# A change to a kernel

A Trainium2 kernel in raw Bass. Each change is traced through the code before it is run; then its result is given, and at the end why.

## The inputs

From the reference program:

~~~python
kernel_name = 'mk_adj_preln_d4_adj_r2_e38b14'
~~~

The reference program's inputs, by name, type and shape:

~~~text
x: float32 [64, 128, 384]
adj: float32 [64, 128, 128]
L0_gnn_Wq: float32 [384, 384]
L0_gnn_Wk: float32 [384, 384]
L0_gnn_Wv: float32 [384, 384]
L0_gnn_bv: float32 [384]
L0_gnn_Wo: float32 [384, 384]
L0_gnn_bo: float32 [384]
L1_gnn_W_left: float32 [384, 384]
L1_gnn_b_left: float32 [384]
L1_gnn_W_self: float32 [384, 384]
L1_gnn_b_self: float32 [384]
L1_gnn_W_right: float32 [384, 384]
L1_gnn_b_right: float32 [384]
L1_gnn_gamma: float32 [384]
L1_gnn_beta: float32 [384]
L2_gnn_Wl: float32 [2, 384, 384]
L2_gnn_bl: float32 [2, 384]
L2_gnn_Ws: float32 [2, 384, 384]
L2_gnn_bs: float32 [2, 384]
L2_gnn_Wr: float32 [2, 384, 384]
L2_gnn_br: float32 [2, 384]
L2_gnn_ln_w: float32 [2, 384]
L2_gnn_ln_b: float32 [2, 384]
L3_gnn_Wq: float32 [384, 384]
L3_gnn_Wk: float32 [384, 384]
L3_gnn_Wv: float32 [384, 384]
L3_gnn_bv: float32 [384]
L3_gnn_Wo: float32 [384, 384]
L3_gnn_bo: float32 [384]
~~~

## The kernel

This version passes the check below. Parts that the changes do not touch are left out, as marked.

~~~python
from contextlib import ExitStack
import concourse.bass as bass
from concourse import mybir
F32 = mybir.dt.float32
F32R = mybir.dt.float32r
ALU = mybir.AluOpType
ACT = mybir.ActivationFunctionType
AX = mybir.AxisListType
GRAPHS, NODES, FEATURES, HEADS = 64, 128, 384, 12
HEAD = FEATURES // HEADS
CHUNKS = FEATURES // 128
PER_CHUNK = HEADS // CHUNKS
GROUP = 4
GROUPS = GRAPHS // GROUP
SCORES = HEADS
BANKS_PER_GROUP = GROUP * CHUNKS
SCALE = float(FEATURES) ** -0.5
EPS_IN, EPS_OUT, EPS_SUM = 1e-5, 1e-12, 1e-10
BIAS_TIMES = {"attention0": 2.0, "attention3": 1.0}
PASSES = ("attention0", "convolution1", "convolution2a", "convolution2b", "attention3")
WEIGHTS, VECTORS = 4, 5
def build(nc, x_in, adj_in, consts_in, weights_in, vectors_in, out):
    x1 = nc.dram_tensor("x_after_0", [GRAPHS, NODES, FEATURES], F32, kind="Internal").ap()
    x2 = nc.dram_tensor("x_after_1", [GRAPHS, NODES, FEATURES], F32, kind="Internal").ap()
    h2 = nc.dram_tensor("h_inside_2", [GRAPHS, NODES, FEATURES], F32, kind="Internal").ap()
    x3 = nc.dram_tensor("x_after_2", [GRAPHS, NODES, FEATURES], F32, kind="Internal").ap()
    source = (x_in, x1, x2, h2, x3)
    residual = (x_in, x1, None, x2, x3)
    target = (x1, x2, h2, x3, out)
    with ExitStack() as ctx:
        def sb(name, shape, dtype=F32):
            return ctx.enter_context(nc.sbuf_tensor(name, shape, dtype))
        def sem(name):
            return ctx.enter_context(nc.semaphore(name))
# ... lines 35 to 38 left out
        minus_half = sb("minus_half", [128, GROUP])
        weights = sb("weights", [128, WEIGHTS, CHUNKS, FEATURES])
        weights_high = sb("weights_high", [128, WEIGHTS, CHUNKS, FEATURES], F32R)
        weights_low = sb("weights_low", [128, WEIGHTS, CHUNKS, FEATURES], F32R)
        vectors = sb("vectors", [128, 2, VECTORS, FEATURES])
        xs = sb("xs", [128, GROUP, FEATURES])
# ... lines 45 to 47 left out
        hs = sb("hs", [128, GROUP, FEATURES])
        adj = sb("adj", [128, GROUP, NODES])
        stats = sb("stats", [128, GROUP, 6])
        moments = sb("moments", [128, GROUP, 2])
        var_eps = sb("var_eps", [128, GROUP])
        neg_mean = sb("neg_mean", [128, GROUP])
        rstd = sb("rstd", [128, GROUP])
# ... lines 55 to 59 left out
        kT = sb("kT", [128, CHUNKS, GROUP, PER_CHUNK, NODES])
        values = sb("values", [128, GROUP, HEADS, 128])
# ... lines 62 to 91 left out
        bank = [ctx.enter_context(nc.psum_tensor(f"bank{i}", [128, 512], F32)) for i in range(8)]
        proj_bank, score_bank, probsT_bank = bank[0:2], bank[2:4], bank[4:6]
# ... lines 94 to 107 stand in the diff
        v_made, v_kept = sem("v_made"), sem("v_kept")
        scores_made, scores_kept = sem("scores_made"), sem("scores_kept")
        max_found, abs_found, max_taken, exp_done = sem("max_found"), sem("abs_found"), sem("max_taken"), sem("exp_done")
        sums_found, sums_inverted, sums_guarded, probs_ready = sem("sums_found"), sem("sums_inverted"), sem("sums_guarded"), sem("probs_ready")
# ... lines 112 to 124 stand in the diff
        right_made, right_kept = sem("right_made"), sem("right_kept")
        own_made, own_copied, own_kept = sem("own_made"), sem("own_copied"), sem("own_kept")
        u_max_found, u_max_scaled, u_exp_done = sem("u_max_found"), sem("u_max_scaled"), sem("u_exp_done")
        e_adj_done, denom_done, denom_inverted = sem("e_adj_done"), sem("denom_done"), sem("denom_inverted")
        attn_done, diag_done, attnT_made, attnT_kept = (
            sem("attn_done"), sem("diag_done"), sem("attnT_made"), sem("attnT_kept"))
        mix_made, mix_kept = sem("mix_made"), sem("mix_kept")
        o_bn, o_mv, o_var, o_pow, o_rstd_done = (
            sem("o_bn"), sem("o_mv"), sem("o_var"), sem("o_pow"), sem("o_rstd_done"))
# ... lines 134 to 141 stand in the diff
            return vectors[:, p % 2, v, :]
# ... lines 143 to 145 left out
        def first_group(p):
            return GROUPS if PASSES[p] == "attention3" else 0 if p == 0 else GROUPS * (p - 1)
        def is_attention(p):
# ... lines 149 to 154 stand in the diff
            with eng.Fori(1, GROUPS - 1) as i:
                body(i + n0, i, False, False)
            body(n0 + GROUPS - 1, GROUPS - 1, False, True)
        block = ctx.enter_context(nc.Block())
        @block.sync
        def _(sp):
            def graphs(dram, i):
# ... lines 162 to 229 stand in the diff
                            store(i - 1, GROUP - 1, GROUP * n, True)
# ... lines 231 to 242 stand in the diff
                pe.matmul(to, left_high, right_high, start=c == 0, stop=False)
                pe.matmul(to, left_high, right_low, start=False, stop=False)
# ... lines 245 to 254 stand in the diff
                        pe.wait_ge(hT_kept, CHUNKS * n + 1)
                    for b in range(GROUP):
                        mm = pe.transpose(proj_bank[c % 2][:, b * 128:(b + 1) * 128],
                                          hs[:, b, c * 128:(c + 1) * 128], ident)
                    mm.then_inc(hT_made, 1)
                def project_chunk(n, w, m, to, made):
# ... lines 261 to 266 left out
                    mm.then_inc(made, 1)
# ... lines 268 to 334 left out
                def body(n, i, first, last):
                    scores(n, 0, 0)
                    scores(n, 0, 1)
                    if not first:
# ... lines 339 to 344 stand in the diff
                        transpose_probs(n - 1, 2, 2)
                    project_v(n, 1)
                    if not first:
# ... lines 348 to 375 left out
                    weigh_values(n, 1, 1)
# ... lines 377 to 382 stand in the diff
                        transpose_h(n + 1, 2, False)
# ... lines 384 to 398 left out
                        project_out(n, 3)
# ... lines 400 to 414 stand in the diff
                        mm = product(to[:, 0:FEATURES], gT_high[:, b % 2, c], gT_low[:, b % 2, c],
                                     weights_high[:, w, c], weights_low[:, w, c], c)
                    mm.then_inc(made, 1)
                def transpose_attn(n, b):
                    pe.wait_ge(attn_done, GROUP * n + b + 1)
                    pe.wait_ge(attnT_kept, GROUP * n + b)
# ... lines 421 to 427 stand in the diff
                    for c in range(CHUNKS):
                        mm = pe.transpose(gT_bank[:, c * 128:(c + 1) * 128], hs[:, b, c * 128:(c + 1) * 128], ident)
                    mm.then_inc(gT_made, 1)
# ... lines 431 to 437 left out
                def mix(n, b):
                    pe.wait_ge(mix_kept, GROUP * n + b)
                    pe.wait_ge(attnT_kept, GROUP * n + b + 1)
                    pe.wait_ge(left_kept, GROUP * n + b + 1)
                    pe.matmul(mix_bank[:, 0:FEATURES], attn_leftT[:], left[:], start=True, stop=False)
                    pe.wait_ge(right_kept, GROUP * n + b + 1)
                    pe.matmul(mix_bank[:, 0:FEATURES], attn_rightT[:], right[:], start=False, stop=True
                              ).then_inc(mix_made, 1)
                def body(n, i, first, last):
# ... lines 447 to 460 stand in the diff
                gram(n0, 0)
                groups_of(pe, p, body)
            pe.wait_ge(consts_loaded, 16)
            for p in range(len(PASSES)):
                (attention if is_attention(p) else convolution)(p)
# ... lines 466 to 480 stand in the diff
                    act.copy(flat(hT_high[:, c]), proj_bank[c % 2][:, :]).then_inc(hT_rounded, 1)
                def keep_q(n, m):
                    act.wait_ge(q_made, CHUNKS * n + m + 1)
                    act.mul(flat(qT[:, m]), proj_bank[(m + 1) % 2][:, :], SCALE).then_inc(q_kept, 1)
                def keep_k(n, m):
                    act.wait_ge(k_made, CHUNKS * n + m + 1)
                    for g in (0, 1):
                        ins = act.copy(kT[g * HEAD:(g + 1) * HEAD, m, :, g],
                                       proj_bank[m % 2][g * HEAD:(g + 1) * HEAD, :].rearrange("p (b n) -> p b n", b=GROUP))
                    ins.then_inc(k_kept_act, 1)
# ... lines 491 to 493 left out
                def keep_probsT(n, b, m):
                    t = CHUNKS * b + m
                    act.wait_ge(probsT_made, BANKS_PER_GROUP * n + t + 1)
                    act.copy(flat(probsT[:, m]), probsT_bank[t % 2][:, :]).then_inc(probsT_kept, 1)
                def round_headsT(n, b):
# ... lines 499 to 505 stand in the diff
                def keep_all_probsT(n, b):
# ... lines 507 to 512 stand in the diff
                    if not first:
                        round_headsT(n - 1, 2)
                    if not first:
# ... lines 516 to 518 left out
                    if not first:
                        keep_probsT(n - 1, 3, 2)
                    if not first:
# ... lines 522 to 536 stand in the diff
                            round_hT(n + 1, c)
# ... lines 538 to 546 left out
                    else:
# ... lines 548 to 551 left out
                        round_headsT(n, 2)
# ... lines 553 to 564 stand in the diff
            def convolution(p):
                def keep_gT(n, b):
                    act.wait_ge(gT_made, GROUP * n + b + 1)
                    act.copy(flat(gT[:, b % 2]), gT_bank[:, 0:FEATURES]).then_inc(gT_kept, 1)
                    act.copy(flat(gT_high[:, b % 2]), gT_bank[:, 0:FEATURES]).then_inc(gT_rounded, 1)
                def copy_own(n, b):
                    act.wait_ge(own_made, GROUP * n + b + 1)
                    act.wait_ge(mix_kept, GROUP * n + b)
                    act.copy(own[:], own_bank[:, 0:FEATURES]).then_inc(own_copied, 1)
                def exponentials(n, b):
# ... lines 575 to 577 left out
                    act.activation(e[:], u_bank[:, 0:128], ACT.Exp, bias=neg_max_scaled[:], scale=SCALE,
                                   accum_out=e_sum[:]).then_inc(u_exp_done, 1)
                def normalise_out(count, b):
                    act.wait_ge(o_rstd_done, count)
# ... lines 582 to 587 stand in the diff
                        if more:
                            keep_gT(n1, b1)
                        if b > 0 or not first:
                            normalise_out(GROUP * n + b, (b - 1) % GROUP)
# ... lines 592 to 628 stand in the diff
                        x_of = held_x[:, b - 2]
                    pool.tensor_tensor(res[:, b], x_of, vector(p, BO), ALU.add).then_inc(res_made, 1)
                def take_max(n, b):
                    pool.wait_ge(abs_found, GROUP * n + b + 1)
                    pool.tensor_tensor(probs[:, b], probs[:, b],
                                       row_max[:, b].unsqueeze(2).to_broadcast([128, HEADS, NODES]),
                                       ALU.subtract).then_inc(max_taken, 1)
                def normalise_probs(n, b):
                    pool.wait_ge(sums_guarded, GROUP * n + b + 1)
                    pool.tensor_tensor(probs[:, b], probs[:, b],
                                       inv_kept[:, b].unsqueeze(2).to_broadcast([128, HEADS, NODES]),
                                       ALU.mult).then_inc(probs_ready, 1)
                def body(n, i, first, last):
                    for b in (0, 1):
                        keep_residual(n, b, first)
                    if not first:
                        normalise_probs(n - 1, 3)
                    take_max(n, 0)
# ... lines 647 to 654 stand in the diff
                    take_max(n, 3)
# ... lines 656 to 666 stand in the diff
                def split_gT(n, b):
                    pool.wait_ge(gT_rounded, GROUP * n + b + 1)
                    pool.tensor_tensor(flat(gT_low[:, b % 2]), flat(gT[:, b % 2]), flat(gT_high[:, b % 2]).bitcast(F32),
                                       ALU.subtract).then_inc(gT_split, 1)
                def out_deviation(count, b):
                    pool.wait_ge(o_var, count)
                    pool.tensor_tensor(o_rstd[:, b % 2:b % 2 + 1], o_var_eps[:], minus_half[:, 0:1], ALU.pow
                                       ).then_inc(o_pow, 1)
                    pool.wait_ge(o_pow, count)
                    pool.tensor_tensor(o_shift[:, b % 2:b % 2 + 1], o_neg_mean[:], o_rstd[:, b % 2:b % 2 + 1],
                                       ALU.mult).then_inc(o_rstd_done, 1)
                def scale_and_shift(count):
                    pool.wait_ge(o_normed, count)
                    pool.tensor_tensor(normed[:], normed[:], vector(p, GAMMA), ALU.mult).then_inc(o_scaled, 1)
# ... lines 681 to 686 stand in the diff
                            out_deviation(GROUP * n + b, (b - 1) % GROUP)
                        if not (last and b == GROUP - 1):
                            split_gT(n1, b1)
# ... lines 690 to 707 stand in the diff
        @block.vector
        def _(dve):
# ... lines 710 to 733 stand in the diff
                def split_hT(n, c):
                    dve.wait_ge(hT_rounded, CHUNKS * n + c + 1)
                    dve.tensor_tensor(flat(hT_low[:, c]), proj_bank[c % 2][:, :], flat(hT_high[:, c]).bitcast(F32),
                                      ALU.subtract).then_inc(hT_kept, 1)
                def keep_k(n, m):
                    dve.wait_ge(k_made, CHUNKS * n + m + 1)
                    for g in (2, 3):
                        ins = dve.tensor_copy(kT[g * HEAD:(g + 1) * HEAD, m, :, g],
                                              proj_bank[m % 2][g * HEAD:(g + 1) * HEAD, :]
                                              .rearrange("p (b n) -> p b n", b=GROUP))
                    ins.then_inc(k_kept_dve, 1)
                def split_headsT(n, b):
                    dve.wait_ge(headsT_rounded, GROUP * n + b + 1)
                    dve.tensor_tensor(flat(headsT_low[:, b % 2]), headsT_bank[:, 0:FEATURES],
                                      flat(headsT_high[:, b % 2]).bitcast(F32), ALU.subtract).then_inc(headsT_kept, 1)
# ... lines 749 to 764 left out
                def find_max(n, b):
                    dve.wait_ge(scores_kept, BANKS_PER_GROUP * n + CHUNKS * b + CHUNKS)
                    dve.tensor_reduce(row_max[:, b], probs[:, b], AX.X, ALU.max).then_inc(max_found, 1)
# ... lines 768 to 783 left out
                def body(n, i, first, last):
# ... lines 785 to 806 left out
                    invert_sums(n, 1)
# ... lines 808 to 815 stand in the diff
                    find_max(n, 2)
                    add_bias(n, 3, 2)
                    find_abs(n, 2)
# ... lines 819 to 829 stand in the diff
                        for m in range(CHUNKS):
                            keep_k(n + 1, m)
                    else:
# ... lines 833 to 837 left out
                        split_headsT(n, 2)
# ... lines 839 to 848 stand in the diff
            def convolution(p):
                BL, BR, BS, GAMMA, BETA = range(5)
                n0 = first_group(p)
                residuals = 0 if p == 1 else -GROUPS
                def keep_side(n, b, to, bank_, v, made, kept):
                    dve.wait_ge(made, GROUP * n + b + 1)
                    dve.tensor_tensor(to[:], bank_[:, 0:FEATURES], vector(p, v), ALU.add).then_inc(kept, 1)
# ... lines 856 to 859 left out
                def find_max(n, b):
                    dve.wait_ge(u_made, GROUP * n + b + 1)
                    dve.tensor_reduce(neg_max[:], u_bank[:, 0:128], AX.X, ALU.max, negate=True).then_inc(u_max_found, 1)
                def attention_rows(n, b):
                    dve.wait_ge(c_adj_loaded[b], 16 * n + 16)
                    dve.wait_ge(u_exp_done, GROUP * n + b + 1)
                    dve.tensor_tensor_reduce(out=e_adj[:], in0=e[:], in1=adj[:, b], scale=1.0, scalar=0.0,
                                             op0=ALU.mult, op1=ALU.add, accum_out=e_adj_sum[:]).then_inc(e_adj_done, 1)
# ... lines 868 to 878 left out
                def mix_own(n, b):
# ... lines 880 to 891 left out
                    dve.tensor_scalar(o_var_eps[:], o_moments[:, 1:2], EPS_OUT, None, ALU.add).then_inc(o_var, 1)
                def keep_y(n, b, count):
                    dve.wait_ge(c_y_stored[b], 16 * n)
                    if residual[p] is not None:
                        dve.wait_ge(c_res_loaded[b], 16 * (n + residuals) + 16)
                    dve.wait_ge(o_shifted, count)
                    if residual[p] is not None:
                        dve.scalar_tensor_tensor(out=ys[:, b], in0=normed[:], scalar=0.0, in1=res[:, b],
                                                 op0=ALU.max, op1=ALU.add).then_inc(c_y_kept, 1)
# ... lines 901 to 914 stand in the diff
                        if b > 0:
                            keep_y(n, b - 1, GROUP * n + b)
                        elif not first:
                            keep_y(n - 1, GROUP - 1, GROUP * n)
# ... lines 919 to 932 stand in the diff
def kernel(x, adj, L0_gnn_Wq, L0_gnn_Wk, L0_gnn_Wv, L0_gnn_bv, L0_gnn_Wo, L0_gnn_bo, L1_gnn_W_left, L1_gnn_b_left,
# ... lines 934 to 947 left out
    weights = (
# ... lines 949 to 967 left out
~~~

## The check

Each version is built for the chip and then run in the instruction-level simulator with its race detector on. The run must end, and the outputs must be finite and agree with the reference within bounds. A version can fail by a data race, a semaphore race, a deadlock, NaN or inf, wrong values, a read of memory that it has not written, or a refusal by the build. The simulator fills memory that was never written with NaN and refuses most reads of bytes that still belong to an earlier tile.

## Change 1, to the kernel above

~~~diff
--- before.py
+++ after.py
@@ -94,14 +94,16 @@
         headsT_bank, y_bank = bank[6], bank[7]
         left_bank, right_bank, own_bank, attnT_bank, gT_bank, u_bank, mix_bank = bank[0:7]
         consts_loaded = sem("consts_loaded")
-        consts_set = sem("consts_set")
-        params_loaded = [sem(f"params_loaded{p}") for p in range(len(PASSES))]
+        keys_zeroed, values_zeroed = sem("keys_zeroed"), sem("values_zeroed")
+        weight_loaded = [sem(f"weight_loaded{w}") for w in range(WEIGHTS)]
+        vectors_loaded = [sem(f"vectors_loaded{p}") for p in range(len(PASSES))]
         pass_done = sem("pass_done")
         weights_rounded, weights_split = sem("weights_rounded"), sem("weights_split")
-        a_x_loaded, a_adj_loaded, x_held = sem("a_x_loaded"), sem("a_adj_loaded"), sem("x_held")
+        x_loaded, h_made = sem("x_loaded"), sem("h_made")
+        bn_done, mv_done, var_done, pow_done, rstd_done = (
+            sem("bn_done"), sem("mv_done"), sem("var_done"), sem("pow_done"), sem("rstd_done"))
+        a_adj_loaded, x_held = sem("a_adj_loaded"), sem("x_held")
         a_y_stored = [sem(f"a_y_stored{half}") for half in range(2)]
-        a_bn, a_mv, a_var, a_rstd = sem("a_bn"), sem("a_mv"), sem("a_var"), sem("a_rstd")
-        a_pow, a_h = sem("a_pow"), sem("a_h")
         hT_made, hT_rounded, hT_kept = sem("hT_made"), sem("hT_rounded"), sem("hT_kept")
         q_made, q_kept = sem("q_made"), sem("q_kept")
         k_made, k_kept_act, k_kept_dve = sem("k_made"), sem("k_kept_act"), sem("k_kept_dve")
@@ -112,13 +114,10 @@
         probsT_made, probsT_kept = sem("probsT_made"), sem("probsT_kept")
         headsT_made, headsT_rounded, headsT_kept = sem("headsT_made"), sem("headsT_rounded"), sem("headsT_kept")
         y_made, a_y_kept, res_made = sem("y_made"), sem("a_y_kept"), sem("res_made")
-        c_x_loaded = sem("c_x_loaded")
         c_h_loaded = [sem(f"c_h_loaded{b}") for b in range(GROUP)]
         c_adj_loaded = [sem(f"c_adj_loaded{b}") for b in range(GROUP)]
         c_res_loaded = [sem(f"c_res_loaded{b}") for b in range(GROUP)]
         c_y_stored = [sem(f"c_y_stored{b}") for b in range(GROUP)]
-        c_bn, c_mv, c_var, c_rstd = sem("c_bn"), sem("c_mv"), sem("c_var"), sem("c_rstd")
-        c_pow, c_h = sem("c_pow"), sem("c_h")
         gT_made, gT_kept, gT_rounded = sem("gT_made"), sem("gT_kept"), sem("gT_rounded")
         gT_split, u_made = sem("gT_split"), sem("u_made")
         left_made, left_kept = sem("left_made"), sem("left_kept")
@@ -134,8 +133,10 @@
         o_normed, o_scaled, o_shifted, c_y_kept = (
             sem("o_normed"), sem("o_scaled"), sem("o_shifted"), sem("c_y_kept"))
         matrices = [len(ms) for ms in weights_in]
-        def params(p):
-            return 16 * (len(weights_in[p]) + len(vectors_in[p]))
+        def loads_of_weight(p, w):
+            return 16 * sum(1 for count in matrices[:p + 1] if w < count)
+        def splits_of_weight(p, w):
+            return sum(matrices[:p]) + w + 1
         def flat(ap):
             return ap.rearrange("p a b -> p (a b)")
         def vector(p, v):
@@ -149,6 +150,13 @@
             return PASSES[p].startswith("attention")
         def normalises(p):
             return PASSES[p] != "convolution2b"
+        def normalised(p, n):
+            return n - first_group(p) + GROUPS * sum(1 for q in range(p) if normalises(q))
+        def next_normalised(p, n, last):
+            if not last:
+                return normalised(p, n + 1) if normalises(p) else None
+            more = p + 1 < len(PASSES) and normalises(p + 1)
+            return normalised(p + 1, first_group(p + 1)) if more else None
         def groups_of(eng, p, body):
             n0 = first_group(p)
             body(n0, 0, True, False)
@@ -162,68 +170,88 @@
                 return dram[bass.ts(i, GROUP)].rearrange("b n d -> n b d")
             def graph(dram, i, b):
                 return dram[bass.ds(i * GROUP + b, 1)].rearrange("b n d -> (b n) d")
-            def load_params(p):
-                for w, m in enumerate(weights_in[p]):
-                    sp.dma_start(weights[:, w], m.rearrange("(c k) n -> k c n", k=128)
-                                 ).then_inc(params_loaded[p], 16)
+            def load_weight(p, w):
+                sp.dma_start(weights[:, w], weights_in[p][w].rearrange("(c k) n -> k c n", k=128)
+                             ).then_inc(weight_loaded[w], 16)
+            def load_vectors(p):
                 for v, vec in enumerate(vectors_in[p]):
-                    sp.dma_start(vector(p, v), vec.partition_broadcast(128)).then_inc(params_loaded[p], 16)
-            def attention(p):
-                n0 = first_group(p)
-                sp.dma_start(xs[:], graphs(source[p], 0)).then_inc(a_x_loaded, 16)
-                sp.dma_start(adj[:], graphs(adj_in, 0)).then_inc(a_adj_loaded, 16)
-                if p == 0:
-                    load_params(0)
+                    sp.dma_start(vector(p, v), vec.partition_broadcast(128)).then_inc(vectors_loaded[p], 16)
+            def load_next_params(p):
                 if p + 1 < len(PASSES):
                     sp.wait_ge(weights_split, sum(matrices[:p + 1]))
-                    load_params(p + 1)
+                    for w in range(matrices[p + 1]):
+                        load_weight(p + 1, w)
+                    load_vectors(p + 1)
+            def wait_stored(p, groups):
+                stored = a_y_stored if is_attention(p) else c_y_stored
+                for s in stored:
+                    sp.wait_ge(s, 16 * (first_group(p) + groups))
+            def load_x(p, i, last):
+                if last:
+                    wait_stored(p, 1)
+                    sp.dma_start(xs[:], graphs(source[p + 1], 0)).then_inc(x_loaded, 16)
+                else:
+                    sp.dma_start(xs[:], graphs(source[p], i + 1)).then_inc(x_loaded, 16)
+            def load_adj(i):
+                sp.dma_start(adj[:], graphs(adj_in, i)).then_inc(a_adj_loaded, 16)
+            def load_adj_of_graph(i, b):
+                sp.dma_start(adj[:, b], graph(adj_in, i, b)).then_inc(c_adj_loaded[b], 16)
+            def attention(p):
+                load_next_params(p)
+                if p > 0:
+                    wait_stored(p - 1, GROUPS)
                 pairs = target[p].rearrange("(i h b) n d -> h n i b d", h=2, b=2)
                 def store(n, i, half):
                     sp.wait_ge(a_y_kept, GROUP * n + 2 * half + 2)
                     sp.dma_start(pairs[half, :, i], ys[:, 2 * half:2 * half + 2]).then_inc(a_y_stored[half], 16)
                 def body(n, i, first, last):
+                    if next_normalised(p, n, last) is not None:
+                        sp.wait_ge(x_held, 2 * n + 2)
+                        load_x(p, i, last)
+                    if not first:
+                        store(n - 1, i - 1, 1)
+                    if not last or p + 1 < len(PASSES):
+                        sp.wait_ge(scores_kept, BANKS_PER_GROUP * n + BANKS_PER_GROUP)
                     if not last:
-                        sp.wait_ge(x_held, 2 * n + 2)
-                        sp.dma_start(xs[:], graphs(source[p], i + 1)).then_inc(a_x_loaded, 16)
-                    if not first:
-                        store(n - 1, i - 1, 1)
-                    if not last:
-                        sp.wait_ge(scores_kept, BANKS_PER_GROUP * n + BANKS_PER_GROUP)
-                        sp.dma_start(adj[:], graphs(adj_in, i + 1)).then_inc(a_adj_loaded, 16)
+                        load_adj(i + 1)
+                    elif p + 1 < len(PASSES):
+                        for b in range(GROUP):
+                            load_adj_of_graph(0, b)
                     store(n, i, 0)
                     if last:
                         store(n, i, 1)
                 groups_of(sp, p, body)
-                for half in range(2):
-                    sp.wait_ge(a_y_stored[half], 16 * (n0 + GROUPS))
             def convolution(p):
-                n0 = first_group(p)
-                if normalises(p):
-                    sp.dma_start(xs[:], graphs(source[p], 0)).then_inc(c_x_loaded, 16)
-                for b in range(GROUP):
-                    if not normalises(p):
-                        sp.dma_start(hs[:, b], graph(source[p], 0, b)).then_inc(c_h_loaded[b], 16)
-                    sp.dma_start(adj[:, b], graph(adj_in, 0, b)).then_inc(c_adj_loaded[b], 16)
-                    if residual[p] is not None:
+                if residual[p] is not None:
+                    for b in range(GROUP):
                         sp.dma_start(res[:, b], graph(residual[p], 0, b)).then_inc(c_res_loaded[b], 16)
-                sp.wait_ge(weights_split, sum(matrices[:p + 1]))
-                load_params(p + 1)
+                load_next_params(p)
+                wait_stored(p - 1, GROUPS)
                 def store(i, b, count, more):
                     sp.wait_ge(c_y_kept, count)
                     sp.dma_start(graph(target[p], i, b), ys[:, b]).then_inc(c_y_stored[b], 16)
                     if more and residual[p] is not None:
                         sp.dma_start(res[:, b], graph(residual[p], i + 1, b)).then_inc(c_res_loaded[b], 16)
                 def body(n, i, first, last):
-                    if not last and normalises(p):
-                        sp.wait_ge(c_h, GROUP * n + GROUP)
-                        sp.dma_start(xs[:], graphs(source[p], i + 1)).then_inc(c_x_loaded, 16)
+                    following = next_normalised(p, n, last)
+                    if following is not None:
+                        sp.wait_ge(h_made, GROUP * following)
+                        load_x(p, i, last)
                     for b in range(GROUP):
+                        sp.wait_ge(e_adj_done, GROUP * n + b + 1)
                         if not last:
-                            sp.wait_ge(e_adj_done, GROUP * n + b + 1)
-                            sp.dma_start(adj[:, b], graph(adj_in, i + 1, b)).then_inc(c_adj_loaded[b], 16)
+                            load_adj_of_graph(i + 1, b)
+                        elif not is_attention(p + 1):
+                            load_adj_of_graph(0, b)
+                        elif b == GROUP - 1:
+                            load_adj(0)
                         if not last and not normalises(p):
                             sp.wait_ge(gT_made, GROUP * n + b + 1)
                             sp.dma_start(hs[:, b], graph(source[p], i + 1, b)).then_inc(c_h_loaded[b], 16)
+                        if last and not normalises(p + 1):
+                            sp.wait_ge(gT_made, GROUP * n + b + 1)
+                            sp.wait_ge(c_y_stored[b], 16 * (first_group(p) + 1))
+                            sp.dma_start(hs[:, b], graph(source[p + 1], 0, b)).then_inc(c_h_loaded[b], 16)
                         if b > 0:
                             store(i, b - 1, GROUP * n + b, not last)
                         elif not first:
@@ -231,12 +259,17 @@
                     if last:
                         store(i, GROUP - 1, GROUP * n + GROUP, False)
                 groups_of(sp, p, body)
-                for b in range(GROUP):
-                    sp.wait_ge(c_y_stored[b], 16 * (n0 + GROUPS))
+            sp.dma_start(xs[:], graphs(x_in, 0)).then_inc(x_loaded, 16)
             sp.dma_start(consts[:], consts_in).then_inc(consts_loaded, 16)
+            for w in range(matrices[0]):
+                load_weight(0, w)
+                if w == 1:
+                    load_adj(0)
+            load_vectors(0)
             for p in range(len(PASSES)):
                 (attention if is_attention(p) else convolution)(p)
                 finish_pass(sp, p)
+            wait_stored(len(PASSES) - 1, GROUPS)
         @block.tensor
         def _(pe):
             def product(to, left_high, left_low, right_high, right_low, c):
@@ -245,10 +278,9 @@
                 return pe.matmul(to, left_low, right_high, start=False, stop=c == CHUNKS - 1)
             def attention(p):
                 WQ, WK, WV, WO = range(4)
-                pe.wait_ge(weights_split, sum(matrices[:p + 1]))
                 def transpose_h(n, c, first):
                     if c == 0:
-                        pe.wait_ge(a_h, GROUP * n + GROUP)
+                        pe.wait_ge(h_made, GROUP * normalised(p, n) + GROUP)
                     if c < 2 and not first:
                         pe.wait_ge(v_kept, GROUP * n - GROUP + 3 + c)
                     if c == 2:
@@ -339,6 +371,8 @@
                         transpose_probs(n - 1, 2, 0)
                         transpose_probs(n - 1, 2, 1)
                     scores(n, 0, 2)
+                    if first:
+                        pe.wait_ge(weights_split, splits_of_weight(p, WV))
                     project_v(n, 0)
                     if not first:
                         weigh_values(n - 1, 2, 0)
@@ -377,6 +411,8 @@
                     if not last:
                         transpose_h(n + 1, 0, False)
                         transpose_h(n + 1, 1, False)
+                    if first:
+                        pe.wait_ge(weights_split, splits_of_weight(p, WO))
                     project_out(n, 0)
                     weigh_values(n, 1, 2)
                     if not last:
@@ -400,15 +436,18 @@
                 n0 = first_group(p)
                 for c in range(CHUNKS):
                     transpose_h(n0, c, True)
+                pe.wait_ge(weights_split, splits_of_weight(p, WQ))
                 for m in range(CHUNKS):
                     project_q(n0, m)
+                pe.wait_ge(weights_split, splits_of_weight(p, WK))
                 for m in range(CHUNKS):
                     project_k(n0, m)
                 groups_of(pe, p, body)
             def convolution(p):
                 WL, WR, WS = range(3)
-                pe.wait_ge(weights_split, sum(matrices[:p + 1]))
-                def project(n, b, w, to, kept, made):
+                def project(n, b, w, to, kept, made, first):
+                    if first and b == 0:
+                        pe.wait_ge(weights_split, splits_of_weight(p, w))
                     pe.wait_ge(gT_split, GROUP * n + b + 1)
                     pe.wait_ge(kept, GROUP * n + b)
                     for c in range(CHUNKS):
@@ -421,7 +460,7 @@
                     pe.transpose(attnT_bank[:, 0:128], attn[:], ident).then_inc(attnT_made, 1)
                 def transpose_g(n, b):
                     if normalises(p):
-                        pe.wait_ge(c_h, GROUP * n + b + 1)
+                        pe.wait_ge(h_made, GROUP * normalised(p, n) + b + 1)
                     else:
                         pe.wait_ge(c_h_loaded[b], 16 * (n - first_group(p)) + 16)
                     pe.wait_ge(gT_rounded, GROUP * n + b)
@@ -447,14 +486,14 @@
                     for b in range(GROUP):
                         more = not (last and b == GROUP - 1)
                         n1, b1 = (n, b + 1) if b + 1 < GROUP else (n + 1, 0)
-                        project(n, b, WL, left_bank, left_kept, left_made)
+                        project(n, b, WL, left_bank, left_kept, left_made, first)
                         transpose_attn(n, b)
                         if more:
                             transpose_g(n1, b1)
-                        project(n, b, WR, right_bank, right_kept, right_made)
+                        project(n, b, WR, right_bank, right_kept, right_made, first)
                         if more:
                             gram(n1, b1)
-                        project(n, b, WS, own_bank, own_copied, own_made)
+                        project(n, b, WS, own_bank, own_copied, own_made, first)
                         mix(n, b)
                 n0 = first_group(p)
                 transpose_g(n0, 0)
@@ -466,15 +505,14 @@
                 finish_pass(pe, p)
         @block.scalar
         def _(act):
-            def normalise(n, b, ready, rstd_done):
+            def normalise(number, b):
                 if b == 0:
-                    act.wait_ge(rstd_done, n + 1)
+                    act.wait_ge(rstd_done, number + 1)
                 act.activation(hs[:, b], xs[:, b], ACT.Relu, bias=shift[:, b:b + 1],
-                               scale=rstd[:, b:b + 1]).then_inc(ready, 1)
-            def round_weights(p):
-                act.wait_ge(params_loaded[p], params(p))
-                for w in range(matrices[p]):
-                    act.copy(flat(weights_high[:, w]), flat(weights[:, w])).then_inc(weights_rounded, 1)
+                               scale=rstd[:, b:b + 1]).then_inc(h_made, 1)
+            def round_weight(p, w):
+                act.wait_ge(weight_loaded[w], loads_of_weight(p, w))
+                act.copy(flat(weights_high[:, w]), flat(weights[:, w])).then_inc(weights_rounded, 1)
             def attention(p):
                 def round_hT(n, c):
                     act.wait_ge(hT_made, CHUNKS * n + c + 1)
@@ -499,7 +537,7 @@
                     act.wait_ge(headsT_made, GROUP * n + b + 1)
                     act.copy(flat(headsT_high[:, b % 2]), headsT_bank[:, 0:FEATURES]).then_inc(headsT_rounded, 1)
                 def hold_x(n):
-                    act.wait_ge(a_x_loaded, 16 * n + 16)
+                    act.wait_ge(x_loaded, 16 * normalised(p, n) + 16)
                     act.wait_ge(res_made, GROUP * n + 2)
                     for b in (2, 3):
                         act.copy(held_x[:, b - 2], xs[:, b]).then_inc(x_held, 1)
@@ -507,6 +545,7 @@
                     for m in range(CHUNKS):
                         keep_probsT(n, b, m)
                 def body(n, i, first, last):
+                    following = next_normalised(p, n, last)
                     if not first:
                         keep_all_probsT(n - 1, 2)
                     hold_x(n)
@@ -522,15 +561,14 @@
                         round_headsT(n - 1, 3)
                     exponentials(n, 1)
                     keep_all_probsT(n, 0)
-                    if not last:
-                        normalise(n + 1, 0, a_h, a_rstd)
+                    if following is not None:
+                        normalise(following, 0)
                     round_headsT(n, 0)
                     keep_probsT(n, 1, 0)
                     keep_probsT(n, 1, 1)
-                    if not last:
-                        normalise(n + 1, 1, a_h, a_rstd)
-                        normalise(n + 1, 2, a_h, a_rstd)
-                        normalise(n + 1, 3, a_h, a_rstd)
+                    if following is not None:
+                        for b in (1, 2, 3):
+                            normalise(following, b)
                     keep_probsT(n, 1, 2)
                     if not last:
                         for c in range(CHUNKS):
@@ -553,12 +591,16 @@
                         keep_all_probsT(n, 3)
                         round_headsT(n, 3)
                 n0 = first_group(p)
-                for b in range(GROUP):
-                    normalise(n0, b, a_h, a_rstd)
+                round_weight(p, 0)
                 for c in range(CHUNKS):
                     round_hT(n0, c)
+                round_weight(p, 1)
                 for m in range(CHUNKS):
                     keep_q(n0, m)
+                    if m < 2:
+                        round_weight(p, 2 + m)
+                if p == 0:
+                    act.wait_ge(keys_zeroed, 1)
                 for m in range(CHUNKS):
                     keep_k(n0, m)
                 groups_of(act, p, body)
@@ -582,6 +624,7 @@
                     act.activation(normed[:], mixed[:, b % 2], ACT.Identity, bias=o_shift[:, b % 2:b % 2 + 1],
                                    scale=o_rstd[:, b % 2:b % 2 + 1]).then_inc(o_normed, 1)
                 def body(n, i, first, last):
+                    following = next_normalised(p, n, last)
                     for b in range(GROUP):
                         more = not (last and b == GROUP - 1)
                         n1, b1 = (n, b + 1) if b + 1 < GROUP else (n + 1, 0)
@@ -592,37 +635,38 @@
                         if more:
                             exponentials(n1, b1)
                         copy_own(n, b)
-                        if b == 2 and not last and normalises(p):
+                        if b == 2 and following is not None:
                             for b2 in range(GROUP):
-                                normalise(n + 1, b2, c_h, c_rstd)
+                                normalise(following, b2)
                     if last:
                         normalise_out(GROUP * n + GROUP, GROUP - 1)
                 n0 = first_group(p)
-                if normalises(p):
-                    for b in range(GROUP):
-                        normalise(n0, b, c_h, c_rstd)
+                round_weight(p, 0)
                 keep_gT(n0, 0)
+                round_weight(p, 1)
                 exponentials(n0, 0)
+                round_weight(p, 2)
                 groups_of(act, p, body)
+            for b in range(GROUP):
+                normalise(0, b)
             for p in range(len(PASSES)):
-                round_weights(p)
                 (attention if is_attention(p) else convolution)(p)
                 finish_pass(act, p)
         @block.gpsimd
         def _(pool):
-            def reciprocal_deviation(n, var_done, pow_done, rstd_done):
+            def reciprocal_deviation(n):
                 pool.wait_ge(var_done, n + 1)
                 pool.tensor_tensor(rstd[:], var_eps[:], minus_half[:], ALU.pow).then_inc(pow_done, 1)
                 pool.wait_ge(pow_done, n + 1)
                 pool.tensor_tensor(shift[:], neg_mean[:], rstd[:], ALU.mult).then_inc(rstd_done, 1)
             def attention(p):
                 BV, BO = range(2)
-                pool.wait_ge(params_loaded[p], params(p))
+                pool.wait_ge(vectors_loaded[p], 16 * len(vectors_in[p]))
                 def keep_residual(n, b, first):
                     if not first:
                         pool.wait_ge(a_y_kept, GROUP * (n - 1) + b + 1)
                     if b < 2:
-                        pool.wait_ge(a_x_loaded, 16 * n + 16)
+                        pool.wait_ge(x_loaded, 16 * normalised(p, n) + 16)
                         x_of = xs[:, b]
                     else:
                         pool.wait_ge(x_held, 2 * n + b - 1)
@@ -647,8 +691,9 @@
                     take_max(n, 1)
                     normalise_probs(n, 0)
                     normalise_probs(n, 1)
-                    if not last:
-                        reciprocal_deviation(n + 1, a_var, a_pow, a_rstd)
+                    following = next_normalised(p, n, last)
+                    if following is not None:
+                        reciprocal_deviation(following)
                     for b in (2, 3):
                         keep_residual(n, b, first)
                     take_max(n, 2)
@@ -656,11 +701,9 @@
                     normalise_probs(n, 2)
                     if last:
                         normalise_probs(n, 3)
-                reciprocal_deviation(first_group(p), a_var, a_pow, a_rstd)
                 groups_of(pool, p, body)
             def convolution(p):
                 BL, BR, BS, GAMMA, BETA = range(5)
-                pool.wait_ge(params_loaded[p], params(p))
                 def add_own_bias(n, b):
                     pool.wait_ge(own_copied, GROUP * n + b + 1)
                     pool.tensor_tensor(own[:], own[:], vector(p, BS), ALU.add).then_inc(own_kept, 1)
@@ -681,6 +724,7 @@
                     pool.wait_ge(o_scaled, count)
                     pool.tensor_tensor(normed[:], normed[:], vector(p, BETA), ALU.add).then_inc(o_shifted, 1)
                 def body(n, i, first, last):
+                    following = next_normalised(p, n, last)
                     for b in range(GROUP):
                         n1, b1 = (n, b + 1) if b + 1 < GROUP else (n + 1, 0)
                         if b > 0 or not first:
@@ -690,18 +734,18 @@
                         if b > 0 or not first:
                             scale_and_shift(GROUP * n + b)
                         add_own_bias(n, b)
-                        if b == 1 and not last and normalises(p):
-                            reciprocal_deviation(n + 1, c_var, c_pow, c_rstd)
+                        if b == 1 and following is not None:
+                            reciprocal_deviation(following)
                     if last:
                         out_deviation(GROUP * n + GROUP, GROUP - 1)
                         scale_and_shift(GROUP * n + GROUP)
-                if normalises(p):
-                    reciprocal_deviation(first_group(p), c_var, c_pow, c_rstd)
                 split_gT(first_group(p), 0)
+                pool.wait_ge(vectors_loaded[p], 16 * len(vectors_in[p]))
                 groups_of(pool, p, body)
             pool.memset(minus_half[:], -0.5)
-            pool.memset(kT[:], 0.0)
-            pool.memset(values[:], 0.0).then_inc(consts_set, 1)
+            pool.memset(kT[:], 0.0).then_inc(keys_zeroed, 1)
+            reciprocal_deviation(0)
+            pool.memset(values[:], 0.0).then_inc(values_zeroed, 1)
             for p in range(len(PASSES)):
                 (attention if is_attention(p) else convolution)(p)
                 finish_pass(pool, p)
@@ -710,24 +754,28 @@
             def wait_in_memset(sem_, value):
                 dve.wait_ge(sem_, value)
                 dve.memset(spare[:], 0.0)
-            def split_weights(p):
-                dve.wait_ge(params_loaded[p], params(p))
-                for w in range(matrices[p]):
-                    dve.wait_ge(weights_rounded, sum(matrices[:p]) + w + 1)
-                    dve.tensor_tensor(flat(weights_low[:, w]), flat(weights[:, w]), flat(weights_high[:, w]).bitcast(F32),
-                                      ALU.subtract).then_inc(weights_split, 1)
-            def moments_of(n, loaded, bn, mv, var):
-                dve.wait_ge(loaded, 16 * n + 16)
+            def split_weight(p, w):
+                dve.wait_ge(weight_loaded[w], loads_of_weight(p, w))
+                dve.wait_ge(weights_rounded, splits_of_weight(p, w))
+                dve.tensor_tensor(flat(weights_low[:, w]), flat(weights[:, w]), flat(weights_high[:, w]).bitcast(F32),
+                                  ALU.subtract).then_inc(weights_split, 1)
+            def wait_stored_before(p, b):
+                if is_attention(p) and p > 0:
+                    dve.wait_ge(c_y_stored[b], 16 * (first_group(p - 1) + GROUPS))
+                elif not is_attention(p) and is_attention(p - 1):
+                    dve.wait_ge(a_y_stored[b // 2], 16 * (first_group(p - 1) + GROUPS))
+            def moments_of(n):
+                dve.wait_ge(x_loaded, 16 * n + 16)
                 for b in range(GROUP):
                     ins = dve.bn_stats(stats[:, b], xs[:, b])
-                ins.then_inc(bn, 1)
-                wait_in_memset(bn, n + 1)
+                ins.then_inc(bn_done, 1)
+                wait_in_memset(bn_done, n + 1)
                 for b in range(GROUP):
                     ins = dve.bn_aggr(moments[:, b], stats[:, b])
-                ins.then_inc(mv, 1)
-                dve.wait_ge(mv, n + 1)
+                ins.then_inc(mv_done, 1)
+                dve.wait_ge(mv_done, n + 1)
                 dve.tensor_scalar(neg_mean[:], moments[:, :, 0], -1.0, None, ALU.mult)
-                dve.tensor_scalar(var_eps[:], moments[:, :, 1], EPS_IN, None, ALU.add).then_inc(var, 1)
+                dve.tensor_scalar(var_eps[:], moments[:, :, 1], EPS_IN, None, ALU.add).then_inc(var_done, 1)
             def attention(p):
                 BV, BO = range(2)
                 n0 = first_group(p)
@@ -808,8 +856,9 @@
                     add_bias(n, 2, 2)
                     if not first:
                         keep_y(n - 1, 3)
-                    if not last:
-                        moments_of(n + 1, a_x_loaded, a_bn, a_mv, a_var)
+                    following = next_normalised(p, n, last)
+                    if following is not None:
+                        moments_of(following)
                     add_bias(n, 3, 0)
                     split_headsT(n, 0)
                     add_bias(n, 3, 1)
@@ -819,11 +868,12 @@
                     if not last:
                         split_hT(n + 1, 0)
                         split_hT(n + 1, 1)
-                    find_max(n, 3)
                     keep_y(n, 0)
                     if not last:
                         split_hT(n + 1, 2)
                         split_headsT(n, 1)
+                    find_max(n, 3)
+                    if not last:
                         find_abs(n, 3)
                         keep_y(n, 1)
                         invert_sums(n, 2)
@@ -839,10 +889,17 @@
                         keep_y(n, 2)
                         split_headsT(n, 3)
                         keep_y(n, 3)
-                moments_of(n0, a_x_loaded, a_bn, a_mv, a_var)
-                split_weights(p)
+                split_weight(p, 0)
                 for c in range(CHUNKS):
                     split_hT(n0, c)
+                for w in (1, 2, 3):
+                    split_weight(p, w)
+                dve.wait_ge(vectors_loaded[p], 16 * len(vectors_in[p]))
+                if p == 0:
+                    dve.wait_ge(keys_zeroed, 1)
+                    dve.wait_ge(values_zeroed, 1)
+                for b in range(GROUP):
+                    wait_stored_before(p, b)
                 for m in range(CHUNKS):
                     keep_k(n0, m)
                 groups_of(dve, p, body)
@@ -901,14 +958,15 @@
                     else:
                         dve.tensor_scalar(ys[:, b], normed[:], 0.0, None, ALU.max).then_inc(c_y_kept, 1)
                 def body(n, i, first, last):
+                    following = next_normalised(p, n, last)
                     for b in range(GROUP):
                         more = not (last and b == GROUP - 1)
                         n1, b1 = (n, b + 1) if b + 1 < GROUP else (n + 1, 0)
                         keep_side(n, b, left, left_bank, BL, left_made, left_kept)
                         split_attn(n, b)
                         keep_side(n, b, right, right_bank, BR, right_made, right_kept)
-                        if b == 1 and not last and normalises(p):
-                            moments_of(n + 1, c_x_loaded, c_bn, c_mv, c_var)
+                        if b == 1 and following is not None:
+                            moments_of(following)
                         if more:
                             find_max(n1, b1)
                             attention_rows(n1, b1)
@@ -919,14 +977,17 @@
                         mix_own(n, b)
                     if last:
                         keep_y(n, GROUP - 1, GROUP * n + GROUP)
-                if normalises(p):
-                    moments_of(n0, c_x_loaded, c_bn, c_mv, c_var)
-                split_weights(p)
+                split_weight(p, 0)
                 find_max(n0, 0)
+                split_weight(p, 1)
+                split_weight(p, 2)
                 attention_rows(n0, 0)
+                dve.wait_ge(vectors_loaded[p], 16 * len(vectors_in[p]))
+                for b in range(GROUP):
+                    wait_stored_before(p, b)
                 groups_of(dve, p, body)
-            dve.wait_ge(consts_set, 1)
             dve.wait_ge(consts_loaded, 16)
+            moments_of(0)
             for p in range(len(PASSES)):
                 (attention if is_attention(p) else convolution)(p)
                 finish_pass(dve, p)
~~~

### Trace

1. The hunks in order.
- Semaphores: `consts_set` becomes `keys_zeroed`, `values_zeroed`; `params_loaded` becomes `weight_loaded[w]`, `vectors_loaded[p]`; the a_/c_ normalisation semaphores merge into `x_loaded`, `h_made`, `bn_done`, `mv_done`, `var_done`, `pow_done`, `rstd_done`.
- Helpers `loads_of_weight`, `splits_of_weight`, `normalised`, `next_normalised`.
- SP: `xs`, `adj`, `hs` of the next pass are loaded inside the last body; end-of-pass store waits move to the next pass.
- PE: waits per weight instead of per pass.
- ACT, Pool, DVE: normalisation of the next pass's group 0 runs in the last body; that of group 0 of pass 0 runs before the passes.
- Pool start: `reciprocal_deviation(0)` goes between the `kT` and `values` memsets.
- DVE: `find_max(n, 3)` moves later; `wait_stored_before` is added; the opening wait on `consts_set` goes.

2. Numbering. `first_group` gives 0, 0, 16, 32, 16. `normalised` gives 0..15 for pass 0, 16..31 for pass 1, 32..47 for pass 2, none for pass 3, and 48..63 for pass 4. `next_normalised` at the last body gives 16, 32, None, 48, None. Every number has one `xs` load, so `16 * n + 16` on `x_loaded` matches; each has four `h_made`. No gap appears.

3. Is `xs` overwritten early? In attention, `sp.wait_ge(x_held, 2 * n + 2)` follows ACT's normalise and `res_made` for the Pool reads. In convolution, `sp.wait_ge(h_made, GROUP * following)` asks for 192 at the end of pass 3, which is what 48 groups give. The moments were read before `rstd_done`. Those waits close it.

4. Does the early load read unstored DRAM? `wait_stored(p, 1)` in the last body asks 16 on both `a_y_stored` halves for pass 0, 16, 272 (pass 2's `hs`: `16 * (first_group(p) + 1)`) and 528 on the `c_y_stored` ones. Group 0's stores were issued fifteen groups earlier. In convolution, `keep_y` waits `c_y_stored[b], 16 * n` before the next store's data exists, so one store per semaphore is in flight and partial increments cannot mix. The attention `keep_y` is left out. Later groups wait for `wait_stored(p - 1, GROUPS)`. The residual load issued before that line reads group 0 of `x1`, already waited for, or `x2` from two passes back.

5. `hs` and `adj`. At pass 2's last body `hs[:, b]` is refilled after `gT_made` for that graph. At pass 3's last body ACT writes `hs` at b = 2 after `keep_gT(n, 3)`, hence after every transpose. For `adj`, pass 0 waits for all scores kept; convolutions wait for `e_adj_done`, and `load_adj(0)` comes at b = 3, after all four. `a_adj_loaded` reaches 272 for n = 16, as `16 * n + 16` requires if the attention reader kept that form; its wait line is left out.

6. Weights. With 4, 3, 3, 3, 4 matrices (as WQ..WO and WL..WS suggest), weight 3 at pass 4 needs 32, its second load. `load_next_params` waits until every split of the pass is done before refilling `weights`. PE waits for its own weight's split before the first use: WQ, WK in the prologue, WV before `project_v(n, 0)`, WO before `project_out(n, 0)`.

7. Can the interleaved prologue block? ACT: weight 0, three `round_hT`, weight 1, keep_q with weights 2 and 3. DVE: split 0, three `split_hT`, splits 1 to 3. From DVE, query projection needs only split 0 and hT, so ACT advances. In convolution ACT does weight 2 after `exponentials`, which needs DVE's `find_max`, queued before split 2. No cycle in the printed lines.

8. `find_max(n, 3)` now follows `keep_y(n, 0)` and `split_headsT(n, 1)`. Those concern graphs 0 and 1 and do not need graph 3's maximum. Outside the last body, `find_abs(n, 3)` was already behind them. No loop.

9. `ys` across passes: `wait_stored_before` asks for 768 on `c_y_stored[b]` before pass 4 and 256 on `a_y_stored[b // 2]` before pass 1. Between convolutions the existing `16 * n` does the work.

10. The removed block `dve.wait_ge(consts_set, 1)`. It covered `kT`, `values` and `minus_half`. For `kT`, ACT and DVE now wait `keys_zeroed` before `keep_k`; for `values`, DVE waits `values_zeroed`. What covers `minus_half`? It is written by `pool.memset(minus_half[:], -0.5)`, with no increment, and read by `pool.tensor_tensor(rstd[:], var_eps[:], minus_half[:], ALU.pow)`.

11. Before: DVE waited for `consts_set`, then `moments_of` raised `a_var`, and Pool waited for `a_var` before the pow. So the memset's completion reached the pow through DVE.

12. After: Pool issues memset `minus_half`, memset `kT` (raises `keys_zeroed`), then `pool.wait_ge(var_done, 1)` and the pow. `var_done` comes from DVE's `moments_of(0)`, which has waited only for `consts_loaded` and `x_loaded`, both DMA semaphores; DVE takes `keys_zeroed` only later, in pass 0's prologue. Pool never waits for `keys_zeroed`. So no semaphore chain leads from the memset to the read.

13. Does Pool's queue order suffice? The kernel does not rely on it elsewhere: `pool.wait_ge(pow_done, n + 1)` sits between pow and mult on the same engine, and `o_scaled` stands between two in-place operations on `normed`. The Trainium skill's GPSIMD page says completion gates whatever waits on the semaphore and does not hold back the next Pool instruction. That page's stale read concerns partitions written by a different core; here each core reads its own partitions, and the long `kT` memset lies between, so the value on silicon would probably be right. As an ordering claim, the read-after-write is still bare; a detector that asks for a completion edge reports it at this first pow.

14. Neighbour: `shift` is written by a mult after `pow_done`; `neg_mean` and `var_eps` come through `var_done`. Only `minus_half` lacks an edge. Later reads in `out_deviation` gain one through DVE's `keys_zeroed` wait.

15. Weighing: the counts and cross-pass prefetches hold on the printed lines. One fault remains, early and independent of schedule: the unordered write and read of `minus_half`. The forecast is a data race at `reciprocal_deviation(0)`; the doubt is whether the detector grants Pool program order across an intervening instruction.

Verdict before the run: it fails with a data race (chance of passing: 36 in 100).

### Result

The version failed with a data race.

~~~text
RaceCondition: Single-core race (core 0)
READ(minus_half) without proper synchronization with prior op WRITE(minus_half) which is Pool instruction #5, but this READ is only synchronized with Pool instructions through #4.
Prior Instruction I-6041 :  PL Memset out=[dt.float32@minus_half_set:[[4, 128], [1, 4]]] mode=Const constant=3204448256 
Current Instruction I-6044 :  PL TensorTensor wait:S[var_done]>=1 out=[dt.float32@rstd_set:[[4, 128], [1, 4]]] in=[dt.float32@var_eps_set:[[4, 128], [1, 4]], dt.float32@minus_half_set:[[4, 128], [1, 4]]] op=AluOpType.pow  update:S[pow_done]++1
~~~

## Trying a fix

Step 12 found it: the read is I-6044, the pow that waits only for `var_done` >= 1. The write is I-6041, Pool instruction #5, and that wait reaches Pool only through #4. Constant 3204448256 is -0.5. A wait for `keys_zeroed` supplies the missing edge.

~~~diff
--- before.py
+++ after.py
@@ -745,4 +745,5 @@
             pool.memset(minus_half[:], -0.5)
             pool.memset(kT[:], 0.0).then_inc(keys_zeroed, 1)
+            pool.wait_ge(keys_zeroed, 1)
             reciprocal_deviation(0)
             pool.memset(values[:], 0.0).then_inc(values_zeroed, 1)
~~~

The `kT` memset follows the `minus_half` memset on Pool and raises `keys_zeroed` once, so the wait covers both, as `consts_set` on the third memset did before. It depends only on Pool's own earlier work, so no loop over waits arises, and no count changes. The remaining risk is a second fault among the passes' prefetches that the early stop hid, or in left-out lines; the traced counts make that the smaller part. Chance of passing: 82 in 100.

The patched version passed the check.

The pass confirms that a completion wait on Pool closes the reported race and that no other fault shows in this check; the patched version was not run on a chip. It cures the fault. The first pow now also waits for the whole `kT` memset, whose result it does not read. An increment on the `minus_half` memset, with a semaphore of its own that Pool waits on, would be the narrower edge; that form was not run.

## Why change 1 failed

The deciding rule is the checker's: Pool program order alone does not order a write before a later Pool read. Before the change, `consts_set` on Pool's last memset reached the pow through DVE's opening wait and its variance. On a chip (not run), harm is unlikely: both operands start at the same partition over 128 partitions, so each core reads what it wrote itself, with the whole `kT` memset between.

The trace in hindsight. The verdict before the run was right. Steps 10 to 12 decided it. The result settles the doubt of step 15: program order across an intervening Pool instruction is not granted.

Step 4 is false in "Group 0's stores were issued fifteen groups earlier": attention's second half and convolution's graph 3 go out in the next body, so fourteen trips before the last. Its conclusion stands. Step 8 is too wide: `split_headsT(n, 1)` stands before `find_max(n, 3)` only under `if not last:`, so in the last body the maximum follows `keep_y(n, 0)` but not that split. Step 12's "only" leaves out `bn_done` and `mv_done`, for which `moments_of(0)` also waits; DVE raises both itself, so no edge from Pool comes in and the conclusion stands. Steps 4 and 5 leaned on left-out lines and said so; step 6's matrix counts were inferred. No second fault was named, and the patched version showed none.

To carry over. When one start-up wait through another engine is split into narrower semaphores, list every buffer the old wait covered. Here `minus_half` had no increment of its own, and its first reader on Pool moved ahead of any wait that covered it.
